# A change to a kernel

A Trainium2 kernel in Tile for eight cores. Each change is traced through the code before it is run; then its result is given, and at the end why.

## The inputs

From the reference program:

~~~python
kernel_name = 'mk_hybrid_d1_jaxref_r8_0c0990'
~~~

The reference program's inputs, by name, type and shape, before any split over the cores:

~~~text
L0_attn_a_x: bfloat16 [32, 256, 128]
L0_attn_a_Wq: bfloat16 [128, 128]
L0_attn_a_bq: bfloat16 [128]
L0_attn_a_Wk: bfloat16 [128, 16]
L0_attn_a_bk: bfloat16 [16]
L0_attn_a_Wv: bfloat16 [128, 16]
L0_attn_a_bv: bfloat16 [16]
L0_attn_a_Wo: bfloat16 [128, 128]
L0_attn_a_bo: bfloat16 [128]
L0_attn_b_Wqkv: bfloat16 [384, 128]
L0_attn_b_Wproj: bfloat16 [128, 128]
L0_attn_b_bproj: bfloat16 [128]
L0_ffn_W_exp: bfloat16 [128, 512]
L0_ffn_b_exp: bfloat16 [512]
L0_ffn_up_weights: bfloat16 [9, 256, 2, 2]
L0_ffn_up_bias: bfloat16 [512]
L0_ffn_down_weights: bfloat16 [9, 256, 2, 2]
L0_ffn_W_con: bfloat16 [512, 128]
L0_ffn_b_con: bfloat16 [128]
L0_ffn_down_bias: bfloat16 [128]
~~~

## The kernel

This version passes the check below. Lines that stand in the diff are not repeated here, as marked.

~~~python
# ... lines 1 to 7 stand in the diff
ALU = mybir.AluOpType
AX = mybir.AxisListType
NB = 4
T = 256
NTOK = NB * T
NEG = -1.0e30
LN_EPS = 1e-5
ATT_EPS = 1e-6
def input_shard_spec():
    return {"L0_attn_a_x": (("core_a", "core_b", "hbm"), None, None)}
def _consts():
    p = np.arange(128)
# ... lines 20 to 33 stand in the diff
    for r in range(4):
        for j in range(4):
            for d in range(8):
                perm[(4 * r + j) * 8 + d, j * 32 + r * 8 + d] = 1.0
    cols["PERM"] = perm
    val = np.ones((128, 4))
    val[0:16, 0] = 0.0
# ... lines 41 to 47 stand in the diff
        o += a.shape[1]
        arrs.append(a)
    return offs, np.concatenate(arrs, axis=1).astype(ml_dtypes.bfloat16)
def _rep():
    r = np.zeros((64, 7, 2, 128))
    for st in range(7):
        s = 1 << st
        for q in range(128):
            r[q % s, st, (q >> st) & 1, q] = 1.0
    return r.astype(ml_dtypes.bfloat16)
def mk(ap, dims, off=0):
    return bass.AP(ap.tensor, ap.offset + off, [list(ap.ap[0])] + [list(d) for d in dims])
def kernel(tc, ins, outs):
    nc = tc.nc
    g = lambda n: ins["L0_" + n][(slice(None),) * len(ins["L0_" + n].shape)]
    x_in = g("attn_a_x")
    out = outs[0][:, :, :]
# ... lines 65 to 75 stand in the diff
            return psB.tile([128, 512], F32, name="bank")
        def bankb():
            return psB.tile([128, 1024], BF, name="bank")
# ... lines 79 to 96 stand in the diff
        wqkv = cp.tile([128, 3, 128], BF, name="wqkv")
# ... lines 98 to 188 stand in the diff
            xcs = wk.tile([128, T], BF, name="xcs")
# ... lines 190 to 221 stand in the diff
                mm(pv[64 * e:64 * e + 64, m * 16:m * 16 + 16], lhsT=XN[b][:, 32 * n:32 * n + 64],
                   rhs=wkv[:, 16:32], start=True, stop=True)
            for e in range(2):
                r_ = slice(64 * e, 64 * e + 64)
# ... lines 226 to 260 stand in the diff
            V.reciprocal(out=ri[:], in_=mk(po[:], [[9, 32]], 8))
            on = wk.tile([128, 32, 8], BF, name="on")
# ... lines 263 to 418 stand in the diff
            S.activation(out=ld[:], in_=pn[:, T:2 * T], func=ACT.Ln, bias=epsc[:])
            rd = wk.tile([128, T], F32, name="rd")
# ... lines 421 to 453 stand in the diff
                base = arm.logical - rank
                phys = [logical_to_physical_core_id(base + r, arm.node_id_4) for r in range(8)]
                masks = [get_dma_mask_from_physical(phys[r], phys[0]) for r in range(8)]
                pa = PhysicalAddress.from_phys(phys[0], node_id=arm.node_id_4)
                if not rank:
# ... lines 459 to 470 stand in the diff
~~~

## The check

Each version is built for the chip and then run in the instruction-level simulator with its race detector on. The run must end, and the outputs must be finite and agree with the reference within bounds. A version can fail by a data race, a semaphore race, a deadlock, NaN or inf, wrong values, a read of memory that it has not written, or a refusal by the build. The simulator fills memory that was never written with NaN and refuses most reads of bytes that still belong to an earlier tile. Tile gives a tile its slot at its first write; tiles of one tag take their slots in the order in which the code first writes them, while other ready work may be reordered; a deadlock over slots is found when the kernel is built. The race detector takes semaphore waits and drains, with what follows from them, as order. Queue order serves between TensorE's matmuls and transposes, except in the row-tile case below; on another engine it does not order a compute instruction's write after an earlier compute instruction's read, whatever the distance. It also counts as data races, when nothing orders them, two engines on one PSUM bank and 32-partition quadrant, reads included; two matmuls from different row tiles of one tiling mode into one bank and quadrant; and two Pool instructions in which different Q7 cores both read or both write the same 16 partitions, the cores being counted from each operand's start partition. A wait on an engine's compute instruction covers its earlier compute instructions. Most reads of SBUF or PSUM bytes last written under another tensor's name are refused, padding included.

## Change 1, to the kernel above

~~~diff
--- before.py
+++ after.py
@@ -1,7 +1,9 @@
 import numpy as np
 import ml_dtypes
 import concourse.bass as bass
+from contextlib import ExitStack
 from concourse import mybir
+from concourse.libnrt import PhysicalAddress, get_dma_mask_from_physical, logical_to_physical_core_id
 BF = mybir.dt.bfloat16
 F32 = mybir.dt.float32
 ACT = mybir.ActivationFunctionType
@@ -20,14 +22,12 @@
     cols = {}
     cols["I"] = np.eye(128)
     cols["C"] = np.eye(128) - 1.0 / 128
-    u = p % 64
-    t = np.arange(32)
-    ok = (u[:, None] >= t[None, :]) & (u[:, None] < t[None, :] + 32)
-    cols["MB"] = np.where(ok, 0.0, NEG)
+    cols["I4"] = (p[:, None] % 32 == p[None, :] % 32).astype(np.float64)
     ta = p % 32
     ua = np.arange(64)
     ok = (ua[None, :] >= ta[:, None]) & (ua[None, :] < ta[:, None] + 32)
-    cols["MA"] = np.where(ok, 0.0, NEG)
+    ma = np.where(ok, 0.0, NEG)
+    cols["MA"] = np.concatenate([ma, ma], axis=1)
     bm = (p[:, None] // 8 == p[None, :] // 8).astype(np.float64)
     cols["BM"] = np.concatenate([bm, bm], axis=1)
     perm = np.zeros((128, 128))
@@ -41,7 +41,7 @@
     val[112:128, 3] = 0.0
     cols["VAL"] = val
     cols["OD"] = np.full((128, 1), 1.0 / 128)
-    cols["ONE"] = np.ones((128, 512))
+    cols["SEL"] = (p[:, None] % 4 == np.arange(4)[None, :]).astype(np.float64)
     offs, arrs, o = {}, [], 0
     for k, a in cols.items():
         offs[k] = (o, a.shape[1])
@@ -65,11 +65,20 @@
     V, S, P, PE, SP = nc.vector, nc.scalar, nc.gpsimd, nc.tensor, nc.sync
     offs, carr = _consts()
     ctab = nc.inline_tensor(carr, name="ctab")
-    from contextlib import ExitStack
-    es = ExitStack()
-    with es:
+    def run(gens):
+        live = [[ge, d] for ge, d in gens]
+        while live:
+            for it in list(live):
+                if it[1] > 0:
+                    it[1] -= 1
+                    continue
+                try:
+                    next(it[0])
+                except StopIteration:
+                    live.remove(it)
+    with ExitStack() as es:
         cp = es.enter_context(tc.sbuf_pool(name="cp", bufs=1))
-        wk = es.enter_context(tc.sbuf_pool(name="wk", bufs=2))
+        wk = es.enter_context(tc.sbuf_pool(name="wk", bufs=4))
         psA = es.enter_context(tc.psum_pool(name="psA", bufs=4))
         psB = es.enter_context(tc.psum_pool(name="psB", bufs=4))
         def bank():
@@ -79,18 +88,9 @@
         def sbank():
             return psA.tile([128, 512], F32, name="sbank")
         mm = PE.matmul
-        xt = cp.tile([128, 8, 128], BF, name="xt")
-        xf = x_in.flatten_outer_dims().rearrange("(t p) d -> p t d", p=128)
+        xt = cp.tile([128, NB, 2, 128], BF, name="xt")
+        xf = x_in.rearrange("b (p t) d -> p b t d", t=2)
         cst = cp.tile([128, carr.shape[1]], BF, name="cst")
-        S.dma_start(out=cst[:], in_=ctab[:])
-        SP.dma_start(out=xt[:, 0:2, :], in_=xf[:, 0:2, :])
-        SP.dma_start(out=xt[:, 2:8, :], in_=xf[:, 2:8, :])
-        def cn(name, rows=slice(0, 128)):
-            o, n = offs[name]
-            return cst[rows, o:o + n]
-        I, C, MB, MA, BM, PERM, VAL, OD, ONE = (cn(k) for k in
-            ("I", "C", "MB", "MA", "BM", "PERM", "VAL", "OD", "ONE"))
-        one_row = cn("ONE", slice(0, 1))
         wq = cp.tile([128, 128], BF, name="wq")
         wkv = cp.tile([128, 32], BF, name="wkv")
         wo = cp.tile([128, 128], BF, name="wo")
@@ -98,91 +98,120 @@
         wpr = cp.tile([128, 128], BF, name="wpr")
         wex = cp.tile([128, 512], BF, name="wex")
         wcn = cp.tile([128, 4, 128], BF, name="wcn")
+        rowq = cp.tile([1, 4, 128], BF, name="rowq")
+        rowk = cp.tile([1, 128], BF, name="rowk")
+        rowo = cp.tile([1, 128], BF, name="rowo")
+        rowp = cp.tile([1, 128], BF, name="rowp")
+        row2 = cp.tile([2, 128], BF, name="row2")
+        rowf = cp.tile([8, 128], BF, name="rowf")
+        bvb = cp.tile([128, 16], BF, name="bvb")
+        ones = cp.tile([2, 512], BF, name="ones")
+        P.memset(rowq[:], 0.0)
+        P.memset(rowk[:], 0.0)
+        P.memset(ones[:], 1.0)
+        one_row = ones[0:1, :]
+        SP.dma_start(out=xt[:, 0], in_=xf[:, 0])
         S.dma_start(out=wq[:], in_=g("attn_a_Wq")[:, :])
+        SP.dma_start(out=cst[:], in_=ctab[:])
         S.dma_start(out=wkv[:, 0:16], in_=g("attn_a_Wk")[:, :])
+        SP.dma_start(out=xt[:, 1:4], in_=xf[:, 1:4])
         S.dma_start(out=wkv[:, 16:32], in_=g("attn_a_Wv")[:, :])
-        rows = cp.tile([1, 18, 128], BF, name="rows")
-        P.memset(rows[:], 0.0)
-        P.memset(mk(rows[:, 4, :], [[32, 4]], 8), 1.0)
         bq = g("attn_a_bq")
-        SP.dma_start(out=rows[:, 0:4, :].rearrange("o j (r s) -> o j r s", r=4)[:, :, :, 0:8],
+        SP.dma_start(out=rowq[:].rearrange("o j (r s) -> o j r s", r=4)[:, :, :, 0:8],
                      in_=bq[:].rearrange("(r j d) -> j r d", r=4, j=4).unsqueeze(0))
         bk = g("attn_a_bk")
         for e in range(2):
-            SP.dma_start(out=rows[:, 4, :].rearrange("o (g e s) -> o g e s", g=2, e=2)[:, :, e, 0:8],
+            SP.dma_start(out=rowk[:].rearrange("o (g e s) -> o g e s", g=2, e=2)[:, :, e, 0:8],
                          in_=bk[:].rearrange("(g d) -> g d", g=2).unsqueeze(0))
-        bvb = cp.tile([128, 16], BF, name="bvb")
         SP.dma_start(out=bvb[:], in_=g("attn_a_bv")[:].unsqueeze(0).to_broadcast([128, 16]))
         SP.dma_start(out=wo[:], in_=g("attn_a_Wo")[:, :])
-        SP.dma_start(out=rows[:, 5, :], in_=g("attn_a_bo")[:].unsqueeze(0))
+        SP.dma_start(out=rowo[:], in_=g("attn_a_bo")[:].unsqueeze(0))
+        def cn(name, rows=slice(0, 128)):
+            o, n = offs[name]
+            return cst[rows, o:o + n]
+        I, C, I4, MA, BM, PERM, VAL, OD, SEL = (cn(k) for k in
+            ("I", "C", "I4", "MA", "BM", "PERM", "VAL", "OD", "SEL"))
         rep = cp.tile([64, 7, 2, 128], BF, name="rep")
-        P.dma_start(out=rep[:], in_=nc.inline_tensor(_rep(), name="reptab")[:, :, :, :])
+        SP.dma_start(out=rep[:], in_=nc.inline_tensor(_rep(), name="reptab")[:, :, :, :])
         tabs = {}
         for nm in ("up", "down"):
             w = g("ffn_%s_weights" % nm)
-            for st in range(7):
+            for st in range(6, -1, -1):
                 nb, s = 256 >> st, 1 << st
                 t = cp.tile([s, nb, 4], BF, name="tab_%s%d" % (nm, st))
-                (P if st % 2 else SP).dma_start(out=t[:], in_=w[st].rearrange("(n s) i j -> s n (i j)", s=s))
+                SP.dma_start(out=t[:], in_=w[st].rearrange("(n s) i j -> s n (i j)", s=s))
                 tabs[nm, st] = t
             v7 = cp.tile([128, 2, 4], BF, name="v7_" + nm)
             v8 = cp.tile([128, 2, 4], BF, name="v8_" + nm)
             SP.dma_start(out=v7[:], in_=w[7].rearrange("(n s) i j -> s n (i j)", s=128))
             SP.dma_start(out=v8[:], in_=w[8].rearrange("(n s) i j -> s n (i j)", s=128))
             tabs[nm, 7], tabs[nm, 8] = v7, v8
-        SP.dma_start(out=wex[:], in_=g("ffn_W_exp")[:, :])
+            if nm == "up":
+                SP.dma_start(out=wex[:], in_=g("ffn_W_exp")[:, :])
         SP.dma_start(out=wcn[:], in_=g("ffn_W_con")[:, :].rearrange("(c p) d -> p c d", p=128))
-        SP.dma_start(out=rows[:, 8:12, :], in_=g("ffn_b_exp")[:].rearrange("(c p) -> c p", p=128).unsqueeze(0))
-        SP.dma_start(out=rows[:, 12:16, :], in_=g("ffn_up_bias")[:].rearrange("(c p) -> c p", p=128).unsqueeze(0))
-        SP.dma_start(out=rows[:, 7, :], in_=g("ffn_b_con")[:].unsqueeze(0))
-        SP.dma_start(out=rows[:, 16, :], in_=g("ffn_down_bias")[:].unsqueeze(0))
-        SP.dma_start(out=rows[:, 6, :], in_=g("attn_b_bproj")[:].unsqueeze(0))
+        SP.dma_start(out=rowf[0:4, :], in_=g("ffn_b_exp")[:].rearrange("(c p) -> c p", p=128))
+        SP.dma_start(out=rowf[4:8, :], in_=g("ffn_up_bias")[:].rearrange("(c p) -> c p", p=128))
+        SP.dma_start(out=row2[0:1, :], in_=g("ffn_b_con")[:].unsqueeze(0))
+        SP.dma_start(out=row2[1:2, :], in_=g("ffn_down_bias")[:].unsqueeze(0))
+        SP.dma_start(out=rowp[:], in_=g("attn_b_bproj")[:].unsqueeze(0))
         SP.dma_start(out=wqkv[:], in_=g("attn_b_Wqkv")[:, :].rearrange("(k e) c -> e k c", e=128))
         SP.dma_start(out=wpr[:], in_=g("attn_b_Wproj")[:, :])
-        xT = [cp.tile([128, T], BF, name="xT%d" % b) for b in range(NB)]
-        for b in range(NB):
-            pb = bankb()
-            for t in range(2):
-                PE.transpose(pb[:, t * 128:(t + 1) * 128], xt[:, 2 * b + t, :], I)
-            V.tensor_copy(out=xT[b][:], in_=pb[:, 0:T])
+        xnt = cp.tile([128, NB, 2, 128], BF, name="xnt")
+        mv = cp.tile([128, NB, 2, 2], F32, name="mv")
+        rs1 = cp.tile([128, NB, 2], F32, name="rs1")
+        def ln1(b):
+            for t in range(2):
+                st = wk.tile([128, 6], F32, name="bst")
+                V.bn_stats(out=st[:], in_=xt[:, b, t, :])
+                V.bn_aggr(out=mv[:, b, t, :], in_=st[:])
+            P.tensor_scalar(out=rs1[:, b, :], in0=mv[:, b, :, 1], scalar1=LN_EPS, scalar2=-0.5, op0=ALU.add, op1=ALU.pow)
+        def ln1n(b):
+            for t in range(2):
+                V.tensor_scalar(out=xnt[:, b, t, :], in0=xt[:, b, t, :], scalar1=mv[:, b, t, 0:1],
+                                scalar2=rs1[:, b, t:t + 1], op0=ALU.subtract, op1=ALU.mult)
         wqp = cp.tile([128, 4, 128], BF, name="wqp")
-        V.memset(wqp[:], 0.0)
-        V.tensor_copy(out=mk(wqp[:, 0, :], [[128, 4], [32, 4], [1, 8]]),
-                      in_=mk(wq[:], [[8, 4], [32, 4], [1, 8]]))
         wkp = cp.tile([128, 128], BF, name="wkp")
-        V.memset(wkp[:], 0.0)
-        V.tensor_copy(out=mk(wkp[:], [[64, 2], [32, 2], [1, 8]]),
-                      in_=mk(wkv[:], [[8, 2], [0, 2], [1, 8]]))
-        bcolA = cp.tile([128, 8], F32, name="bcolA")
-        pb = bank()
-        for k in range(6):
-            mm(pb[:, k:k + 1], lhsT=rows[:, k, :], rhs=one_row[:, 0:1], start=True, stop=True)
-        V.tensor_copy(out=bcolA[:, 0:6], in_=pb[:, 0:6])
         Kp = [cp.tile([128, T + 32], BF, name="Kp%d" % b) for b in range(NB)]
         XN = [cp.tile([128, T + 32], BF, name="XN%d" % b) for b in range(NB)]
         V2 = [cp.tile([128, 4, 2, 18], BF, name="V2_%d" % b) for b in range(NB)]
-        bvm = cp.tile([128, 4, 16], BF, name="bvm")
-        V.tensor_tensor(out=bvm[:], in0=mk(bvb[:], [[0, 4], [1, 16]]), in1=mk(VAL, [[1, 4], [0, 16]]), op=ALU.mult)
-        for b in range(NB):
-            V.tensor_copy(out=mk(Kp[b][:], [[T + 16, 2], [1, 16]]), in_=mk(bcolA[:, 4:5], [[0, 2], [0, 16]]))
+        P.memset(wqp[:], 0.0)
+        P.memset(wkp[:], 0.0)
+        mhalf = cp.tile([128, 2], F32, name="mhalf")
+        P.memset(mhalf[:], -0.5)
+        ln1(0)
+        def presets(b):
             P.memset(mk(XN[b][:], [[T + 16, 2], [1, 16]]), 0.0)
+            P.memset(mk(Kp[b][:], [[T + 16, 2], [1, 16]]), 0.0)
             P.memset(V2[b][:], 0.0)
             P.memset(mk(V2[b][0:64], [[18, 8]], 8), 1.0)
             P.memset(mk(V2[b][64:128], [[18, 8]], 17), 1.0)
-        kpz = cp.tile([128, 1], F32, name="kpz")
+        presets(0)
+        V.tensor_copy(out=mk(wqp[:, 0, :], [[128, 4], [32, 4], [1, 8]]),
+                      in_=mk(wq[:], [[8, 4], [32, 4], [1, 8]]))
+        V.tensor_copy(out=mk(wkp[:], [[64, 2], [32, 2], [1, 8]]),
+                      in_=mk(wkv[:], [[8, 2], [0, 2], [1, 8]]))
+        ln1n(0)
+        for b in range(1, NB):
+            ln1(b)
+            presets(b)
+        bcolA = cp.tile([128, 8], F32, name="bcolA")
+        bvm = cp.tile([128, 4, 16], BF, name="bvm")
         wop = cp.tile([128, 128], BF, name="wop")
-        pb = bank()
-        mm(pb[:, 0:128], lhsT=PERM, rhs=wo[:], start=True, stop=True)
-        V.tensor_copy(out=wop[:], in_=pb[:, 0:128])
-        augk = cp.tile([1, 128], BF, name="augk")
-        P.memset(augk[:], 0.0)
-        P.memset(mk(augk[:], [[32, 4]], 8), 1.0)
-        pb = bank()
-        mm(pb[:, 0:32], lhsT=augk[:], rhs=one_row[:, 0:32], start=True, stop=True)
-        for b in range(NB):
-            V.tensor_copy(out=mk(Kp[b][:], [[T + 16, 2], [1, 16]]), in_=mk(pb[:, 0:32], [[16, 2], [1, 16]]))
-        mhalf = cp.tile([128, 2], F32, name="mhalf")
-        P.memset(mhalf[:], -0.5)
+        m1 = cp.tile([128, 1], F32, name="m1")
+        P.memset(m1[:], -1.0)
+        epsc = cp.tile([128, 1], F32, name="epsc")
+        P.memset(epsc[:], ATT_EPS)
+        def setup_a():
+            pb = bank()
+            for k in range(4):
+                mm(pb[:, k:k + 1], lhsT=rowq[:, k, :], rhs=one_row[:, 0:1], start=True, stop=True)
+            mm(pb[:, 4:5], lhsT=rowk[:], rhs=one_row[:, 0:1], start=True, stop=True)
+            V.tensor_copy(out=bcolA[:, 0:5], in_=pb[:, 0:5])
+            V.tensor_tensor(out=bvm[:], in0=mk(bvb[:], [[0, 4], [1, 16]]), in1=mk(VAL, [[1, 4], [0, 16]]), op=ALU.mult)
+        def setup_o():
+            pb = bank()
+            mm(pb[:, 0:128], lhsT=PERM, rhs=wo[:], start=True, stop=True)
+            S.copy(out=wop[:], in_=pb[:, 0:128])
         def layernorm(xTb, xn_out):
             p1 = bank()
             mm(p1[:, 0:T], lhsT=C, rhs=xTb, start=True, stop=True)
@@ -190,32 +219,57 @@
             S.copy(out=xcs[:], in_=p1[:, 0:T])
             sq = wk.tile([128, T], BF, name="sq")
             V.tensor_tensor(out=sq[:], in0=xcs[:], in1=xcs[:], op=ALU.mult)
+            yield
             p2 = bank()
             for t in range(2):
-                mm(p2[:, T + t:T + t + 1], lhsT=sq[:, t * 128:(t + 1) * 128], rhs=OD, start=True, stop=True)
+                mm(p2[:, t:t + 1], lhsT=sq[:, t * 128:(t + 1) * 128], rhs=OD, start=True, stop=True)
             vv = wk.tile([128, 2], F32, name="vv")
-            V.tensor_scalar(out=vv[:], in0=p2[:, T:T + 2], scalar1=LN_EPS, scalar2=None, op0=ALU.add)
+            V.tensor_scalar(out=vv[:], in0=p2[:, 0:2], scalar1=LN_EPS, scalar2=None, op0=ALU.add)
             rs = wk.tile([128, 2], BF, name="rs")
             P.tensor_tensor(out=rs[:], in0=vv[:], in1=mhalf[:], op=ALU.pow)
+            yield
+            yield
             p3 = bank()
             for t in range(2):
                 mm(p3[:, t * 128:(t + 1) * 128], lhsT=mk(rs[:, t:t + 1], [[0, 128]]), rhs=I, start=True, stop=True)
             V.tensor_tensor(out=xn_out, in0=xcs[:], in1=p3[:, 0:T], op=ALU.mult)
+            yield
         x1 = [cp.tile([128, T], BF, name="x1_%d" % b) for b in range(NB)]
+        x2 = [cp.tile([128, T], BF, name="x2_%d" % b) for b in range(NB)]
+        x3 = [cp.tile([128, T], BF, name="x3_%d" % b) for b in range(NB)]
+        xn1 = [cp.tile([128, T], BF, name="xn1_%d" % b) for b in range(NB)]
+        xn2 = [cp.tile([128, T], BF, name="xn2_%d" % b) for b in range(NB)]
+        xn3 = [cp.tile([128, T], BF, name="xn3_%d" % b) for b in range(NB)]
+        yo = cp.tile([128, NB, 2, 128], BF, name="yo")
         def attn_a(b):
+            if b:
+                ln1n(b)
+            pb = bankb()
+            for t in range(2):
+                PE.transpose(mk(pb[:], [[2, 128]], t), xnt[:, b, t, :], I)
             xn = XN[b][:, 16:16 + T]
-            layernorm(xT[b][:], xn)
+            S.copy(out=xn, in_=pb[:, 0:T])
+            if b == 0:
+                setup_a()
+            yield
             Q = wk.tile([128, 1024], BF, name="Q")
             for h in range(2):
                 pq = bank()
                 for j in range(2):
                     mm(pq[:, j * T:(j + 1) * T], lhsT=wqp[:, 2 * h + j, :], rhs=xn, start=True, stop=True)
-                V.tensor_tensor(out=mk(Q[:], [[32, 2], [128, 8], [1, 32]], 64 * h),
-                                in0=mk(pq[:], [[T, 2], [32, 8], [1, 32]]),
-                                in1=mk(bcolA[:, 2 * h:2 * h + 1], [[1, 2], [0, 8], [0, 32]]), op=ALU.add)
+                if h == 0:
+                    V.tensor_tensor(out=mk(Q[:], [[32, 2], [128, 8], [1, 32]], 64 * h),
+                                    in0=mk(pq[:], [[T, 2], [32, 8], [1, 32]]),
+                                    in1=mk(bcolA[:, 2 * h:2 * h + 1], [[1, 2], [0, 8], [0, 32]]), op=ALU.add)
+                else:
+                    for j in range(2):
+                        S.activation(out=mk(Q[:], [[128, 8], [1, 32]], 64 * h + 32 * j),
+                                     in_=mk(pq[:], [[32, 8], [1, 32]], j * T), func=ACT.Identity,
+                                     bias=bcolA[:, 2 * h + j:2 * h + j + 1])
             pk = bank()
             mm(pk[:, 0:T], lhsT=wkp[:], rhs=xn, start=True, stop=True)
             S.activation(out=Kp[b][:, 16:16 + T], in_=pk[:, 0:T], func=ACT.Identity, bias=bcolA[:, 4:5])
+            yield
             pv = bank()
             for n in range(8):
                 m, e = n // 2, n % 2
@@ -226,35 +280,45 @@
                 V.tensor_tensor(out=mk(V2[b][r_], [[36, 4], [18, 2], [1, 8]], 9 * e),
                                 in0=pv[r_, 0:64].rearrange("p (m g d) -> p m g d", m=4, g=2),
                                 in1=bvm[r_].rearrange("p m (g d) -> p m g d", g=2), op=ALU.add)
+            if b == 0:
+                setup_o()
             mx = wk.tile([128, 4, 8], BF, name="mx")
-            for r in range(4):
-                pa = sbank()
-                mm(pa[:], lhsT=I, rhs=mk(MA, [[0, 8], [1, 64]]), start=True, stop=True)
-                rr = slice(32 * r, 32 * r + 32)
+            rr = [slice(32 * r, 32 * r + 32) for r in range(4)]
+            for h in range(2):
+                yield
+                R2 = (2 * h, 2 * h + 1)
+                pa = {r: sbank() for r in R2}
+                for r in R2:
+                    mm(pa[r][:], lhsT=I4[rr[r], :], rhs=mk(MA[rr[r], :], [[0, 8], [1, 64]]), start=True, stop=True)
                 for n in range(8):
-                    mm(pa[:, n * 64:(n + 1) * 64], lhsT=Q[rr, 128 * n:128 * n + 128],
-                       rhs=Kp[b][rr, 32 * n:32 * n + 64], start=False, stop=True, skip_group_check=True)
-                V.tensor_reduce(out=mx[:, r, :], in_=pa[:].rearrange("p (n u) -> p n u", n=8),
-                                axis=AX.X, op=ALU.max, negate=True)
-            pt = bankb()
-            PE.transpose(pt[0:32, 0:128], mx[:].rearrange("p r n -> p (r n)"), I)
-            mT = wk.tile([32, 128], BF, name="mT")
-            V.tensor_copy(out=mT[:], in_=pt[0:32, 0:128])
-            for r in range(4):
-                SP.dma_start(out=Q[32 * r + 8:32 * r + 9, :], in_=mT[8 * r:8 * r + 8, :])
+                    for r in R2:
+                        mm(pa[r][:, n * 64:(n + 1) * 64], lhsT=Q[rr[r], 128 * n:128 * n + 128],
+                           rhs=Kp[b][rr[r], 32 * n:32 * n + 64], start=False, stop=True, skip_group_check=True)
+                for r in R2:
+                    V.tensor_reduce(out=mx[:, r, :], in_=pa[r][:].rearrange("p (n u) -> p n u", n=8),
+                                    axis=AX.X, op=ALU.max, negate=True)
             PT = wk.tile([128, 4, 512], BF, name="PT")
-            for r in range(4):
-                ps = sbank()
-                mm(ps[:], lhsT=I, rhs=mk(MB, [[0, 16], [1, 32]]), start=True, stop=True)
-                rr = slice(32 * r, 32 * r + 32)
+            for h in range(2):
+                yield
+                R2 = (2 * h, 2 * h + 1)
+                ps = {r: sbank() for r in R2}
+                for r in R2:
+                    mm(ps[r][:], lhsT=MA[rr[r], :], rhs=mk(I4[rr[r], :], [[0, 4], [1, 128]]), start=True, stop=True)
                 for n in range(8):
                     m, e = n // 2, n % 2
-                    mm(ps[64 * e:64 * e + 64, m * 128:(m + 1) * 128], lhsT=Kp[b][rr, 32 * n:32 * n + 64],
-                       rhs=Q[rr, 128 * n:128 * n + 128], start=False, stop=True, skip_group_check=True)
-                S.activation(out=PT[:, r, :], in_=ps[:], func=ACT.Exp)
+                    for r in R2:
+                        mm(ps[r][64 * e:64 * e + 64, m * 128:(m + 1) * 128], lhsT=Kp[b][rr[r], 32 * n:32 * n + 64],
+                           rhs=Q[rr[r], 128 * n:128 * n + 128], start=False, stop=True, skip_group_check=True)
+                for r in R2:
+                    for n in range(8):
+                        m, e = n // 2, n % 2
+                        mm(ps[r][64 * e:64 * e + 64, m * 128:(m + 1) * 128], lhsT=mk(mx[:, r, n:n + 1], [[0, 64]]),
+                           rhs=I, start=False, stop=True, skip_group_check=True)
+                    S.activation(out=PT[:, r, :], in_=ps[r][:], func=ACT.Exp)
+            yield
             po = bank()
-            for m in range(4):
-                for r in range(4):
+            for r in range(4):
+                for m in range(4):
                     mm(mk(po[:], [[36, 2], [1, 9]], m * 72 + r * 9), lhsT=PT[:, r, m * 128:(m + 1) * 128],
                        rhs=V2[b][:, m, r // 2, :], start=True, stop=True)
             ri = wk.tile([128, 32], F32, name="ri")
@@ -263,156 +327,173 @@
             V.tensor_tensor(out=on[:], in0=mk(po[:], [[9, 32], [1, 8]]), in1=mk(ri[:], [[1, 32], [0, 8]]), op=ALU.mult)
             oT = wk.tile([128, T], BF, name="oT")
             V.transpose(out=oT[:], in_=on[:].rearrange("p n d -> p (n d)"))
+            yield
             py = bank()
-            mm(py[:, 0:T], lhsT=wop[:], rhs=oT[:], start=True, stop=False)
-            mm(py[:, 0:T], lhsT=I, rhs=xT[b][:], start=False, stop=True)
-            S.activation(out=x1[b][:], in_=py[:, 0:T], func=ACT.Identity, bias=bcolA[:, 5:6])
-        for b in range(NB):
-            attn_a(b)
-        Gm = {}
-        for nm in ("up", "down"):
-            f0, f1 = bank(), bank()
-            o = 0
-            F = {}
-            for st in range(7):
-                nb, s = 256 >> st, 1 << st
-                dst = f0[:] if st == 0 else f1[:, o:o + 2 * nb]
-                for i in range(2):
-                    mm(dst, lhsT=rep[0:s, st, i, :], rhs=tabs[nm, st][:, :, 2 * i:2 * i + 2],
-                       start=(i == 0), stop=(i == 1))
-                F[st] = dst
-                if st:
-                    o += 2 * nb
-            gp = wk.tile([128, 8], BF, name="gst6")
-            V.tensor_copy(out=gp[:], in_=F[6])
-            for st in range(5, -1, -1):
-                n = 256 >> st
-                gn = cp.tile([128, 512], BF, name="G_" + nm) if st == 0 else wk.tile([128, 2 * n], BF, name="gst%d" % st)
-                V.tensor_tensor(out=gn[:].rearrange("p (n j) -> p n j", j=2), in0=F[st].rearrange("p (n j) -> p n j", j=2),
-                                in1=mk(gp[:], [[1, n], [0, 2]]), op=ALU.mult)
-                gp = gn
-            Gm[nm] = gp
-        Vc = {}
-        for nm in ("up", "down"):
-            vc = cp.tile([128, 2, 2, 2, 2], BF, name="Vc_" + nm)
-            for c1o in range(2):
-                P.tensor_tensor(out=vc[:, c1o], in0=mk(tabs[nm, 8][:], [[4, 2], [1, 2], [0, 2]], 2 * c1o),
-                                in1=mk(tabs[nm, 7][:], [[2, 2], [4, 2], [1, 2]]), op=ALU.mult)
-            Vc[nm] = vc
-        bcolB = cp.tile([128, 16], F32, name="bcolB")
-        pb = bank()
-        for k, src in enumerate((8, 9, 10, 11, 12, 13, 14, 15, 6)):
-            mm(pb[:, k:k + 1], lhsT=rows[:, src, :], rhs=one_row[:, 0:1], start=True, stop=True)
-        mm(pb[:, 9:10], lhsT=rows[:, 7, :], rhs=one_row[:, 0:1], start=True, stop=False)
-        mm(pb[:, 9:10], lhsT=rows[:, 16, :], rhs=one_row[:, 0:1], start=False, stop=True)
-        V.tensor_copy(out=bcolB[:, 0:10], in_=pb[:, 0:10])
-        bex = cp.tile([128, 4], BF, name="bex")
-        V.tensor_copy(out=bex[:], in_=bcolB[:, 0:4])
-        wexT = cp.tile([128, 4, 128], BF, name="wexT")
-        pb = bankb()
-        for c in range(4):
-            PE.transpose(pb[:, c * 128:(c + 1) * 128], wex[:, c * 128:(c + 1) * 128], I)
-        S.copy(out=wexT[:].rearrange("p c d -> p (c d)"), in_=pb[:, 0:512])
-        muT = cp.tile([128, 4, 128], BF, name="muT")
-        pb = bankb()
-        for c in range(4):
-            PE.transpose(pb[:, c * 128:(c + 1) * 128], Gm["up"][:, c * 128:(c + 1) * 128], I)
-        S.copy(out=muT[:].rearrange("p c d -> p (c d)"), in_=pb[:, 0:512])
-        R = cp.tile([128, 4, 128], BF, name="R")
-        pb, pb2 = bank(), bank()
-        for c in range(4):
-            mm(pb[:, c * 128:(c + 1) * 128], lhsT=muT[:, c, :], rhs=wexT[:, c, :], start=True, stop=True)
-            mm(pb2[:, c:c + 1], lhsT=muT[:, c, :], rhs=bex[:, c:c + 1], start=True, stop=True)
-        S.copy(out=R[:].rearrange("p c d -> p (c d)"), in_=pb[:])
-        rb = cp.tile([128, 4], F32, name="rb")
-        V.tensor_copy(out=rb[:], in_=pb2[:, 0:4])
-        b1 = cp.tile([128, 4], F32, name="b1")
-        b1t = cp.tile([128, 4, 4], F32, name="b1t")
-        V.tensor_tensor(out=b1t[:], in0=Vc["up"][:].rearrange("p a b c d -> p (a b) (c d)"),
-                        in1=mk(rb[:], [[0, 4], [1, 4]]), op=ALU.mult)
-        V.tensor_reduce(out=b1[:], in_=b1t[:], axis=AX.X, op=ALU.add)
-        V.tensor_tensor(out=b1[:], in0=b1[:], in1=bcolB[:, 4:8], op=ALU.add)
-        Du = cp.tile([128, 4, 4, 128], BF, name="Du")
-        Wd = cp.tile([128, 4, 4, 128], BF, name="Wd")
-        for c in range(4):
-            P.tensor_tensor(out=Du[:, c], in0=mk(I, [[0, 4], [1, 128]]),
-                            in1=mk(Vc["up"][:], [[4, 4], [0, 128]], c), op=ALU.mult)
-        for c in range(4):
-            P.tensor_tensor(out=Wd[:, c], in0=mk(wcn[:, c, :], [[0, 4], [1, 128]]),
-                            in1=mk(Vc["down"][:], [[1, 4], [0, 128]], 4 * c), op=ALU.mult)
-        W1 = cp.tile([128, 512], BF, name="W1")
-        pb = bank()
-        for c in range(4):
-            mm(pb[:], lhsT=R[:, c, :], rhs=Du[:, c].rearrange("p a b -> p (a b)"), start=(c == 0), stop=(c == 3))
-        S.copy(out=W1[:], in_=pb[:])
-        W2 = cp.tile([128, 4, 128], BF, name="W2")
-        pb = bank()
-        for c in range(4):
-            for co in range(4):
-                mm(pb[:, c * 128:(c + 1) * 128], lhsT=Gm["down"][:, c * 128:(c + 1) * 128], rhs=Wd[:, co, c, :],
-                   start=(co == 0), stop=(co == 3))
-        S.copy(out=W2[:].rearrange("p c d -> p (c d)"), in_=pb[:])
-        wqkvT = cp.tile([128, 3, 128], BF, name="wqkvT")
-        wprT = cp.tile([128, 128], BF, name="wprT")
-        pb = bankb()
-        for k in range(3):
-            PE.transpose(pb[:, k * 128:(k + 1) * 128], wqkv[:, k, :], I)
-        PE.transpose(pb[:, 384:512], wpr[:], I)
-        S.copy(out=wqkvT[:].rearrange("p c d -> p (c d)"), in_=pb[:, 0:384])
-        S.copy(out=wprT[:], in_=pb[:, 384:512])
-        x2 = [cp.tile([128, T], BF, name="x2_%d" % b) for b in range(NB)]
-        x3 = [cp.tile([128, T], BF, name="x3_%d" % b) for b in range(NB)]
-        yo = cp.tile([128, 8, 128], BF, name="yo")
+            mm(py[:, 0:T], lhsT=rowo[:], rhs=one_row[:, 0:T], start=True, stop=True)
+            for t in range(2):
+                mm(mk(py[:], [[2, 128]], t), lhsT=xt[:, b, t, :], rhs=I, start=False, stop=True, skip_group_check=True)
+            mm(py[:, 0:T], lhsT=wop[:], rhs=oT[:], start=False, stop=True, skip_group_check=True)
+            S.copy(out=x1[b][:], in_=py[:, 0:T])
+            yield
+            yield from layernorm(x1[b][:], xn1[b][:])
+        W = {}
+        def prep():
+            Gm, Vc = {}, {}
+            for nm in ("up", "down"):
+                vc = cp.tile([128, 2, 2, 2, 2], BF, name="Vc_" + nm)
+                for c1o in range(2):
+                    P.tensor_tensor(out=vc[:, c1o], in0=mk(tabs[nm, 8][:], [[4, 2], [1, 2], [0, 2]], 2 * c1o),
+                                    in1=mk(tabs[nm, 7][:], [[2, 2], [4, 2], [1, 2]]), op=ALU.mult)
+                Vc[nm] = vc
+            for nm in ("up", "down"):
+                f0, f1 = bank(), bank()
+                o = 0
+                F = {}
+                for st in range(6, -1, -1):
+                    nb, s = 256 >> st, 1 << st
+                    dst = f0[:] if st == 0 else f1[:, o:o + 2 * nb]
+                    for i in range(2):
+                        mm(dst, lhsT=rep[0:s, st, i, :], rhs=tabs[nm, st][:, :, 2 * i:2 * i + 2],
+                           start=(i == 0), stop=(i == 1))
+                    F[st] = dst
+                    if st:
+                        o += 2 * nb
+                gp = wk.tile([128, 8], BF, name="gst6")
+                V.tensor_copy(out=gp[:], in_=F[6])
+                for st in range(5, -1, -1):
+                    n = 256 >> st
+                    gn = cp.tile([128, 512], BF, name="G_" + nm) if st == 0 else wk.tile([128, 2 * n], BF, name="gst%d" % st)
+                    V.tensor_tensor(out=gn[:].rearrange("p (n j) -> p n j", j=2), in0=F[st].rearrange("p (n j) -> p n j", j=2),
+                                    in1=mk(gp[:], [[1, n], [0, 2]]), op=ALU.mult)
+                    gp = gn
+                Gm[nm] = gp
+                yield
+            Du = cp.tile([128, 4, 4, 128], BF, name="Du")
+            Wd = cp.tile([128, 4, 4, 128], BF, name="Wd")
+            for c in range(4):
+                P.tensor_tensor(out=Du[:, c], in0=mk(I, [[0, 4], [1, 128]]),
+                                in1=mk(Vc["up"][:], [[4, 4], [0, 128]], c), op=ALU.mult)
+                yield
+            for c in range(4):
+                P.tensor_tensor(out=Wd[:, c], in0=mk(wcn[:, c, :], [[0, 4], [1, 128]]),
+                                in1=mk(Vc["down"][:], [[1, 4], [0, 128]], 4 * c), op=ALU.mult)
+                yield
+            bcolB = cp.tile([128, 8], F32, name="bcolB")
+            pb = bankb()
+            PE.transpose(pb[:, 0:8], rowf[:], I[0:8, 0:8])
+            V.tensor_copy(out=bcolB[:], in_=pb[:, 0:8])
+            bex = cp.tile([128, 4], BF, name="bex")
+            V.tensor_copy(out=bex[:], in_=pb[:, 0:4])
+            wexT = cp.tile([128, 4, 128], BF, name="wexT")
+            pb = bankb()
+            for c in range(4):
+                PE.transpose(pb[:, c * 128:(c + 1) * 128], wex[:, c * 128:(c + 1) * 128], I)
+            S.copy(out=wexT[:].rearrange("p c d -> p (c d)"), in_=pb[:, 0:512])
+            yield
+            muT = cp.tile([128, 4, 128], BF, name="muT")
+            pb = bankb()
+            for c in range(4):
+                PE.transpose(pb[:, c * 128:(c + 1) * 128], Gm["up"][:, c * 128:(c + 1) * 128], I)
+            S.copy(out=muT[:].rearrange("p c d -> p (c d)"), in_=pb[:, 0:512])
+            yield
+            R = cp.tile([128, 4, 128], BF, name="R")
+            pb, pb2 = bank(), bank()
+            for c in range(4):
+                mm(pb[:, c * 128:(c + 1) * 128], lhsT=muT[:, c, :], rhs=wexT[:, c, :], start=True, stop=True)
+                mm(pb2[:, c:c + 1], lhsT=muT[:, c, :], rhs=bex[:, c:c + 1], start=True, stop=True)
+            S.copy(out=R[:].rearrange("p c d -> p (c d)"), in_=pb[:])
+            rb = cp.tile([128, 4], F32, name="rb")
+            V.tensor_copy(out=rb[:], in_=pb2[:, 0:4])
+            yield
+            b1 = cp.tile([128, 4], F32, name="b1")
+            b1t = cp.tile([128, 4, 4], F32, name="b1t")
+            V.tensor_tensor(out=b1t[:], in0=Vc["up"][:].rearrange("p a b c d -> p (a b) (c d)"),
+                            in1=mk(rb[:], [[0, 4], [1, 4]]), op=ALU.mult)
+            V.tensor_reduce(out=b1[:], in_=b1t[:], axis=AX.X, op=ALU.add)
+            V.tensor_tensor(out=b1[:], in0=b1[:], in1=bcolB[:, 4:8], op=ALU.add)
+            b1hl = cp.tile([128, 8], BF, name="b1hl")
+            V.tensor_copy(out=b1hl[:, 0:4], in_=b1[:])
+            V.tensor_tensor(out=b1hl[:, 4:8], in0=b1[:], in1=b1hl[:, 0:4], op=ALU.subtract)
+            W1 = cp.tile([128, 512], BF, name="W1")
+            pb = bank()
+            for c in range(4):
+                mm(pb[:], lhsT=R[:, c, :], rhs=Du[:, c].rearrange("p a b -> p (a b)"), start=(c == 0), stop=(c == 3))
+            S.copy(out=W1[:], in_=pb[:])
+            yield
+            b1T = cp.tile([8, 128], BF, name="b1T")
+            pb = bankb()
+            PE.transpose(pb[0:8, 0:128], b1hl[:], I)
+            V.tensor_copy(out=b1T[:], in_=pb[0:8, 0:128])
+            yield
+            W2 = cp.tile([128, 4, 128], BF, name="W2")
+            pb = bank()
+            for c in range(4):
+                for co in range(4):
+                    mm(pb[:, c * 128:(c + 1) * 128], lhsT=Gm["down"][:, c * 128:(c + 1) * 128], rhs=Wd[:, co, c, :],
+                       start=(co == 0), stop=(co == 3))
+            S.copy(out=W2[:].rearrange("p c d -> p (c d)"), in_=pb[:])
+            yield
+            wqkvT = cp.tile([128, 3, 128], BF, name="wqkvT")
+            wprT = cp.tile([128, 128], BF, name="wprT")
+            pb = bankb()
+            for k in range(3):
+                PE.transpose(pb[:, k * 128:(k + 1) * 128], wqkv[:, k, :], I)
+            PE.transpose(pb[:, 384:512], wpr[:], I)
+            S.copy(out=wqkvT[:].rearrange("p c d -> p (c d)"), in_=pb[:, 0:384])
+            S.copy(out=wprT[:], in_=pb[:, 384:512])
+            W.update(W1=W1, W2=W2, b1T=b1T, wqkvT=wqkvT, wprT=wprT)
         vext = [cp.tile([128, 2, 256], BF, name="vext%d" % b) for b in range(NB)]
         for b in range(NB):
             P.memset(vext[b][:, :, 128:256], 1.0)
-        def ffn_h(xin):
-            xn = wk.tile([128, T], BF, name="xnf")
-            layernorm(xin, xn[:])
+        every = cp.tile([128, NB, 7, 256], BF, name="every")
+        P.memset(every[:], 0.0)
+        def ffn_h(xn):
             G = wk.tile([128, 4, T], BF, name="Gf")
             for h in range(2):
                 ph = sbank()
                 for j in range(2):
                     c = 2 * h + j
-                    mm(ph[:, j * T:(j + 1) * T], lhsT=W1[:, c * 128:(c + 1) * 128], rhs=xn[:], start=True, stop=True)
-                for j in range(2):
-                    c = 2 * h + j
-                    S.activation(out=G[:, c, :], in_=ph[:, j * T:(j + 1) * T], func=ACT.Gelu, bias=b1[:, c:c + 1])
+                    o = ph[:, j * T:(j + 1) * T]
+                    mm(o, lhsT=W["b1T"][:], rhs=mk(SEL[0:8, c:c + 1], [[0, T]]), start=True, stop=False)
+                    mm(o, lhsT=W["W1"][:, c * 128:(c + 1) * 128], rhs=xn, start=False, stop=True)
+                S.activation(out=G[:, 2 * h:2 * h + 2, :].rearrange("p c t -> p (c t)"), in_=ph[:], func=ACT.Gelu)
             return G
         def ffn1(b):
-            G = ffn_h(x1[b][:])
+            G = ffn_h(xn1[b][:])
+            yield
             py = bank()
-            mm(py[:, 0:T], lhsT=I, rhs=x1[b][:], start=True, stop=False)
-            for c in range(4):
-                mm(py[:, 0:T], lhsT=W2[:, c, :], rhs=G[:, c, :], start=False, stop=(c == 3))
-            V.tensor_scalar(out=x2[b][:], in0=py[:, 0:T], scalar1=bcolB[:, 9:10], scalar2=None, op0=ALU.add)
-        m1 = cp.tile([128, 1], F32, name="m1")
-        P.memset(m1[:], -1.0)
-        epsc = cp.tile([128, 1], F32, name="epsc")
-        P.memset(epsc[:], ATT_EPS)
+            o = py[:, 0:T]
+            mm(o, lhsT=row2[:], rhs=ones[:, 0:T], start=True, stop=False)
+            mm(o, lhsT=I, rhs=x1[b][:], start=False, stop=False)
+            for c in range(4):
+                mm(o, lhsT=W["W2"][:, c, :], rhs=G[:, c, :], start=False, stop=(c == 3))
+            V.tensor_copy(out=x2[b][:], in_=o)
+            yield
+            yield from layernorm(x2[b][:], xn2[b][:])
         def attn_b(b):
-            xn = wk.tile([128, T], BF, name="xnb")
-            layernorm(x2[b][:], xn[:])
+            xn = xn2[b]
             pq, pv = bank(), bank()
             mm(pq[:], lhsT=one_row[:, 0:128], rhs=one_row[:], start=True, stop=True)
-            mm(pq[:, 0:T], lhsT=wqkvT[:, 0, :], rhs=xn[:], start=False, stop=True, skip_group_check=True)
-            for t in range(2):
-                mm(pq[:, T + t * 128:T + (t + 1) * 128], lhsT=xn[:, t * 128:(t + 1) * 128], rhs=wqkvT[:, 1, :],
+            mm(pq[:, 0:T], lhsT=W["wqkvT"][:, 0, :], rhs=xn[:], start=False, stop=True, skip_group_check=True)
+            for t in range(2):
+                mm(pq[:, T + t * 128:T + (t + 1) * 128], lhsT=xn[:, t * 128:(t + 1) * 128], rhs=W["wqkvT"][:, 1, :],
                    start=False, stop=True, skip_group_check=True)
-                mm(pv[:, t * 128:(t + 1) * 128], lhsT=xn[:, t * 128:(t + 1) * 128], rhs=wqkvT[:, 2, :],
+                mm(pv[:, t * 128:(t + 1) * 128], lhsT=xn[:, t * 128:(t + 1) * 128], rhs=W["wqkvT"][:, 2, :],
                    start=True, stop=True)
             ee = wk.tile([128, 512], BF, name="ee")
             S.activation(out=ee[:], in_=pq[:], func=ACT.Exp, bias=m1[:])
             ph = wk.tile([128, 512], BF, name="phi")
             V.scalar_tensor_tensor(out=ph[:], in0=ee[:], scalar=1.0, in1=pq[:], op0=ALU.min, op1=ALU.max)
-            V.tensor_copy(out=vext[b][:, :, 0:128], in_=pv[:, 0:T].rearrange("p (t e) -> p t e", t=2))
+            S.copy(out=vext[b][:, :, 0:128], in_=pv[:, 0:T].rearrange("p (t e) -> p t e", t=2))
+            yield
             pkv = bank()
             for t in range(2):
                 mm(pkv[:, 0:256], lhsT=ph[:, T + t * 128:T + (t + 1) * 128], rhs=vext[b][:, t, :],
                    start=(t == 0), stop=(t == 1))
             kv = wk.tile([128, 256], BF, name="kv")
             V.tensor_tensor(out=kv[:], in0=pkv[:, 0:256], in1=BM, op=ALU.mult)
-            pn = bank()
+            yield
+            pn = sbank()
             mm(pn[:, T:2 * T], lhsT=kv[:, 128:256], rhs=ph[:, 0:T], start=True, stop=True)
             mm(pn[:, 0:T], lhsT=kv[:, 0:128], rhs=ph[:, 0:T], start=True, stop=True)
             ld = wk.tile([128, T], F32, name="ld")
@@ -421,33 +502,29 @@
             S.activation(out=rd[:], in_=ld[:], func=ACT.Exp, scale=-1.0)
             ob = wk.tile([128, T], BF, name="ob")
             V.tensor_tensor(out=ob[:], in0=pn[:, 0:T], in1=rd[:], op=ALU.mult)
+            yield
             py = bank()
-            mm(py[:, 0:T], lhsT=I, rhs=x2[b][:], start=True, stop=False)
-            mm(py[:, 0:T], lhsT=wprT[:], rhs=ob[:], start=False, stop=True)
-            V.tensor_scalar(out=x3[b][:], in0=py[:, 0:T], scalar1=bcolB[:, 8:9], scalar2=None, op0=ALU.add)
-        ycb = cp.tile([1, 128], BF, name="ycb")
+            mm(py[:, 0:T], lhsT=rowp[:], rhs=one_row[:, 0:T], start=True, stop=False)
+            mm(py[:, 0:T], lhsT=I, rhs=x2[b][:], start=False, stop=False)
+            mm(py[:, 0:T], lhsT=W["wprT"][:], rhs=ob[:], start=False, stop=True)
+            V.tensor_copy(out=x3[b][:], in_=py[:, 0:T])
+            yield
+            yield from layernorm(x3[b][:], xn3[b][:])
         def ffn2(b):
-            G = ffn_h(x3[b][:])
+            G = ffn_h(xn3[b][:])
+            yield
             py = bank()
             for t in range(2):
                 o = py[:, t * 128:(t + 1) * 128]
-                ts = slice(t * 128, (t + 1) * 128)
-                mm(o, lhsT=x3[b][:, ts], rhs=I, start=True, stop=False)
-                mm(o, lhsT=one_row[:, 0:128], rhs=rows[:, 7, :], start=False, stop=False)
-                mm(o, lhsT=one_row[:, 0:128], rhs=rows[:, 16, :], start=False, stop=False)
+                mm(o, lhsT=ones[:, 0:128], rhs=row2[:], start=True, stop=False)
+                mm(o, lhsT=mk(x3[b][:], [[2, 128]], t), rhs=I, start=False, stop=False)
                 for c in range(4):
-                    mm(o, lhsT=G[:, c, ts], rhs=W2[:, c, :], start=False, stop=(c == 3))
-            V.tensor_copy(out=yo[:, 2 * b:2 * b + 2, :], in_=py[:, 0:T].rearrange("p (t d) -> p t d", t=2))
-        for b in range(NB):
-            ffn1(b)
-        for b in range(NB):
-            attn_b(b)
-        for b in range(NB):
-            ffn2(b)
-        every = cp.tile([128, NB, 7, 256], BF, name="every")
-        P.memset(every[:], 0.0)
-        yof = yo[:].rearrange("p t d -> p (t d)")
-        from concourse.libnrt import PhysicalAddress, get_dma_mask_from_physical, logical_to_physical_core_id
+                    mm(o, lhsT=mk(G[:, c, :], [[2, 128]], t), rhs=W["W2"][:, c, :], start=False, stop=(c == 3))
+            V.tensor_copy(out=yo[:, b].rearrange("p t d -> p (t d)"), in_=py[:, 0:T])
+        run([(attn_a(0), 0), (prep(), 1), (attn_a(1), 2), (attn_a(2), 4), (attn_a(3), 6)])
+        run([(ffn1(b), 0) for b in range(NB)])
+        run([(attn_b(b), 0) for b in range(NB)])
+        run([(ffn2(b), 0) for b in range(NB)])
         with tc.collective(replica_groups=[list(range(8))], shared_outs=[every[:]], sems=NB) as cc:
             for arm in tc.SwitchCoreId([mybir.EngineType.Pool], n=128):
                 rank = arm.logical % 8
@@ -459,12 +536,12 @@
                     cc.wait_entry_barrier(synchronizes=[every[:]])
                 for b in range(NB):
                     if rank:
-                        cc.remote_dma(every[:, b, rank - 1, :], yof[:, b * 256:(b + 1) * 256], remote_sem=cc.sems[b],
-                                      pid=pa.pnc, routing_id=pa.rid, dma_engine_mask=masks[rank])
+                        cc.remote_dma(every[:, b, rank - 1, :], yo[:, b].rearrange("p t d -> p (t d)"),
+                                      remote_sem=cc.sems[b], pid=pa.pnc, routing_id=pa.rid, dma_engine_mask=masks[rank])
                     else:
                         cc.wait_inc(cc.sems[b], sum(bin(m).count("1") for m in masks[1:]), acquire=[every[:, b]])
-        of = out.flatten_outer_dims().rearrange("(r t p) d -> p r t d", r=8, p=128)
+        of = out.rearrange("(r b) (p t) d -> p b r (t d)", r=8, t=2)
         for b in range(NB):
-            SP.dma_start(out=of[:, 0, 2 * b:2 * b + 2], in_=yo[:, 2 * b:2 * b + 2, :])
-            for r in range(1, 8):
-                (SP if r % 2 else S).dma_start(out=of[:, r, 2 * b:2 * b + 2], in_=every[:, b, r - 1, :].rearrange("p (t d) -> p t d", t=2))
+            SP.dma_start(out=of[:, b, 0], in_=yo[:, b].rearrange("p t d -> p (t d)"))
+        for b in range(NB):
+            (SP if b % 2 else S).dma_start(out=of[:, b, 1:8], in_=every[:, b])
~~~

### Trace

1. Hunks in order.
   - Imports: `ExitStack` and the libnrt names move up.
   - `_consts`: `I4` replaces `MB`, `MA` widens to 128 columns, `SEL` replaces `ONE`.
   - Pools: `run` round-robins generators; `wk` goes from 2 to 4 buffers; psA and psB stay at 4 banks each.
   - `xt` becomes [128, 4, 2, 128] with token 2p+t. `rows` splits into `rowq`, `rowk`, `rowo`, `rowp`, `row2`, `rowf`. DMAs move to SP.
   - The first layernorm uses `bn_stats` into `xnt`. `Kp` padding and row 8 become zero.
   - `layernorm` gains yields.
   - `attn_a`: strided transposes, row tiles paired in two banks, and the max added by matmul instead of the `mT` DMA.
   - `prep` becomes a generator, and `b1` is added through `b1T` and `SEL`.
   - FFN and attn_b biases go through matmul; `pn` moves to psA; the output layout becomes (p t).

2. Constants. `ok` for `MA` has shape [128, 64], and doubled it is 128 columns. `lhsT=I4[rr[r], :]` against `MA[rr[r], :]` sums 32 rows: output row p receives MA[p%32, u]. Q columns are 128n+64h+32j+t, so p%32 = t, the right mask row. For `ps` the operands swap: output (u, q) is MA[q%32, u%64]. `SEL[0:8, c]` selects rows c and c+4, which is high plus low of `b1`. All values agree.

3. Do paired row tiles meet in a bank? For h=0, `pa[0]` and `pa[1]` are separate `sbank` tiles, so two banks, and so are `pa[2]` and `pa[3]` for h=1. Within `pa[r]` every matmul uses rows 32r to 32r+31. In `ps[r]` the later matmuls with `lhsT=mk(mx[:, r, n:n+1], [[0, 64]])` span K=128, a different tiling mode, so they are not two row tiles of one mode. The opening `start=True` matmul covers 128 partitions and 512 columns, hence all bits are set and later `start=False` matmuls add. This closes.

4. Max shift. The matmul gives sum over k of mx[k,r,n]·I[k,q] = mx[q,r,n], with `negate=True` already applied. The old row 8 of Q and Kp carried the same value. Now `P.memset(rowk[:], 0.0)` and the zeroed `wkp` leave row 8 at zero, so nothing is added twice. Padding is zeroed by `P.memset(mk(Kp[b][:], [[T + 16, 2], [1, 16]]), 0.0)`.

5. Slots. Does any bank stay live over a yield? `p1`, `p2`, `p3`, `pq`, `pk`, `pv`, `po`, `py`, `f0/f1` and `pb/pb2` are each written and read before the next yield. `Q`, `mx`, `PT`, `xcs` do cross yields, but at most four generators hold them and `wk` has 4 slots. `ri`, `on` stay inside a segment. No cycle over slots appears.

6. First writes of new names. `setup_a` fills `bcolA` and `bvm` in attn_a(0)'s first segment, before any use. `setup_o` fills `wop` two segments later, before its `py`. `prep` ends in `W.update`, inside the first `run`, before `ffn1`. `rowf[0:4]`, `rowf[4:8]`, `row2[0:1]`, `row2[1:2]` are covered by DMA. All are written.

7. New operands. `P.tensor_scalar` works on SBUF only (`mv`, `rs1`). `ln1n` passes two fp32 pointer scalars, one dtype as the Vector page requires. `S.copy` from PSUM to SBUF is legal. These close.

8. Token order. `xf = x_in.rearrange("b (p t) d -> p b t d", t=2)` places token 2p+t at partition p. To restore natural order, attn_a issues `PE.transpose(mk(pb[:], [[2, 128]], t), xnt[:, b, t, :], I)` and reads `S.copy(out=xn, in_=pb[:, 0:T])`. `pb` is `bankb()`, bf16, so this is a 2-byte transpose with an output step of 2 elements, 4 bytes. Does each element land where the pattern says?
   - The Trainium skill's PSUM page states that a transpose of 1- or 2-byte elements writes two slots as one 4-byte word, the word of the first slot's address; the second slot takes the other half whatever its own address. It names a stepped output as one whose elements land elsewhere.
   - t=0: slot 0 addresses column 0 and slot 1 column 2. Word 0 receives both, in columns 0 and 1. Slots 2 and 3 address columns 4 and 6; both land in 4 and 5. The last pair, slots 126 and 127, lands in 252 and 253.
   - t=1: slot 0 addresses column 1, so word 0 again: column 1 receives it and column 0 receives slot 1. The last pair lands in 253 and 252.
   - Columns 2, 3, 6, 7, up to 254, 255 receive nothing, and t=1 overwrites t=0.

   The old code wrote `pb[:, t * 128:(t + 1) * 128]`, unit step, where pairs are aligned words. No later line fills the gaps before the `S.copy`.

9. What does the copy then read? For b=0 `pb` is the first psB tile written, so half its first 256 columns hold bytes never written in this kernel, and the simulator fills such memory with NaN. `xn` feeds `pq`, `pk` and `pv`, so the damage would reach every output. This is a real fault on every schedule, if the transposes run as the page describes.

10. The other interleaves. `mm(mk(py[:], [[2, 128]], t), lhsT=xt[:, b, t, :], rhs=I, ...)` is a matmul into fp32, where each stepped element is a whole word; it lands at 2q+t. `ffn2` reads `mk(x3[b][:], [[2, 128]], t)`, a stepped SBUF read, and `yo[p, b, t]` matches `of`'s (p t). Only the bf16 transpose is affected.

11. PSUM sharing of readers. `pq` in attn_b is read by ScalarE, then by VectorE through `ee`; `pn` by ScalarE, then by VectorE through `rd`. Data dependences order both.

12. Collective. `every` is zeroed earlier, but `cc.wait_entry_barrier(synchronizes=[every[:]])` still stands, `remote_dma` sends 256 elements per batch as before, and `acquire=[every[:, b]]` precedes the loads out.

13. Weighing. Banks, slots, masks and biases close. The one fault is the stepped 2-byte transpose: it leaves alternate pairs of columns unwritten, and `S.copy` reads them in attn_a(0)'s first segment, ahead of any output comparison. A read of unwritten PSUM is the expected first failure, with NaN following from it. What remains open is whether the strided pattern is executed by pairs, as the page measured, or element by element, in which case the version would pass.

Verdict before the run: it reads memory that it has not written, or goes out of bounds (chance of passing: 38 in 100).

### Result

The version was refused by the build.

~~~text
AssertionError: tensor_scalar on nc.gpsimd: op0=add and op1=pow must each be one of bypass, add, subtract, mult, max, min, is_equal, is_gt, is_ge, is_le, is_lt, the Pool engine's TENSOR_SCALAR op set (neuron-cc: NCC_IXCG966 "Instruction engine check failed (Pool)"; a bit-vector op pair is a Vector-engine-only form there, NCC_IBIR766). not_equal and the bit-vector ops run on nc.vector.tensor_scalar; divide, pow, mod and abs_max on neither engine's tensor_scalar
~~~

## Trying a fix

The message refuses a `tensor_scalar` on `nc.gpsimd` whose ops are `add` and `pow`, because `pow` is outside the Pool engine's TENSOR_SCALAR set. Change 1 brings it in at `P.tensor_scalar(out=rs1[:, b, :], ..., op0=ALU.add, op1=ALU.pow)` inside `ln1`, first built by `ln1(0)`. Step 7 looked only at the memory of `mv` and `rs1`, not at the op set. The same message says `pow` runs on neither engine's `tensor_scalar`, so moving the line to Vector is no cure. A repair must supply (variance + `LN_EPS`) to the power -0.5 in legal forms. `layernorm` already has them: a Vector `tensor_scalar` add, then a Pool `tensor_tensor` pow against `mhalf`, which is set before `ln1(0)`. No other printed `tensor_scalar` uses `pow`.

~~~diff
--- before.py
+++ after.py
@@ -165,5 +165,7 @@
                 V.bn_stats(out=st[:], in_=xt[:, b, t, :])
                 V.bn_aggr(out=mv[:, b, t, :], in_=st[:])
-            P.tensor_scalar(out=rs1[:, b, :], in0=mv[:, b, :, 1], scalar1=LN_EPS, scalar2=-0.5, op0=ALU.add, op1=ALU.pow)
+            va = wk.tile([128, 2], F32, name="va")
+            V.tensor_scalar(out=va[:], in0=mv[:, b, :, 1], scalar1=LN_EPS, scalar2=None, op0=ALU.add)
+            P.tensor_tensor(out=rs1[:, b, :], in0=va[:], in1=mhalf[:], op=ALU.pow)
         def ln1n(b):
             for t in range(2):
~~~

Both new instructions have forms that the passing kernel used, with equal [128, 2] fp32 shapes, and `va` takes 8 bytes of data per partition in each of four slots before padding. The refused form is gone. The larger risk is the fault that the refusal hid: the stepped bf16 transposes of step 8. If the simulator writes them in pairs, half the columns that `S.copy` reads stay unwritten. That risk makes failure somewhat likelier than passing. Chance of passing: 42 in 100.

The patched version stopped with an error in the simulator.

~~~text
concourse.bass_interp.WorkerFailure: Worker process crashed during simulation: 1 (exit code 1), 2 (exit code 1), 3 (exit code 1), 4 (exit code 1), 5 (exit code 1), 6 (exit code 1), 7 (exit code 1), 8 (exit code 1)
Worker 1 raised ValueError: I-309: a transpose of bfloat16 elements into bank_308 with access pattern [[1024, 128], [2, 128]] ([step in elements, count], the partitions first). The tensor engine writes 2-byte slots (a 1-byte element takes a whole slot) two at a time, as one aligned 4-byte word, so some of these elements would land at other addresses than the pattern gives. Use one run of adjacent slots, or runs of an even number of adjacent slots that each start on a 4-byte boundary.
(The other workers' errors are in this exception's `raised`, and on stderr.)
~~~

### A second try, on top of the first

The first try's cause was right and its patch held: the build no longer refuses, and the fault of step 8, which the refusal hid, now shows. I-309 is a bfloat16 transpose into `bank_308` with pattern [[1024, 128], [2, 128]], which is `PE.transpose(mk(pb[:], [[2, 128]], t), xnt[:, b, t, :], I)` in `attn_a`. Its 128 slots stand 2 elements, 4 bytes, apart, so the second slot of each pair would go into the first one's word. A repair that keeps the bfloat16 transpose must give it adjacent slots and still deliver token 2q+t in order. Writing block t at columns 128t to 128t+127 does the first. The ScalarE copy can do the second, reading column 128t+q into column 16+2q+t of `XN[b]`. The other stepped PSUM output, into `py`, is an fp32 matmul.

~~~diff
--- before.py
+++ after.py
@@ -249,7 +249,7 @@
             pb = bankb()
             for t in range(2):
-                PE.transpose(mk(pb[:], [[2, 128]], t), xnt[:, b, t, :], I)
+                PE.transpose(pb[:, t * 128:(t + 1) * 128], xnt[:, b, t, :], I)
             xn = XN[b][:, 16:16 + T]
-            S.copy(out=xn, in_=pb[:, 0:T])
+            S.copy(out=mk(XN[b][:], [[2, 128], [1, 2]], 16), in_=mk(pb[:], [[1, 128], [128, 2]]))
             if b == 0:
                 setup_a()
~~~

Each transpose now has one run of 128 adjacent slots starting at byte 0 or 256, the form of the earlier kernel. The copy covers all 256 columns on both sides, 16 to 271 of `XN[b]`, with both access patterns shaped 128 by 2, so every byte read is written and the token order holds. No slot or bank is added. What remains is a fault further on, in the row-tile pairs, the bias matmuls or the collective, which no run has yet reached. Chance of passing: 77 in 100.

The patched version passed the check.

The pass confirms that nothing behind the build's refusal and I-309 fails the check; the patched version was not run on a chip. The patch cures both faults. It gives up the one-instruction Pool form and leaves the token interleave to the `S.copy` instead of the transposes. Two copies, one for each `t`, could also have restored the token order. "The other stepped PSUM output, into `py`" is false: `mk(po[:], [[36, 2], [1, 9]], m * 72 + r * 9)` is stepped too, also in fp32.

## Why change 1 failed

The deciding rule comes from the build: on Pool each op of a `tensor_scalar` must be in the instruction's own set, and `pow` is outside it. The earlier kernel was protected because `layernorm` used its `tensor_scalar` for the add alone and took the power in a Pool `tensor_tensor`. A separate `tensor_scalar` with `pow` would have been refused too.

The second fault's rule is the one on the Trainium skill's PSUM page that step 8 quotes. The simulator enforces it by refusing the access pattern outright, before any element is misplaced. The unit-step transposes of the earlier kernel kept every pair in one aligned word.

On a chip. The build refuses this version, so no program exists and nothing reaches a chip.

The trace in hindsight. Step 7 went wrong. It cleared the call with "`P.tensor_scalar` works on SBUF only (`mv`, `rs1`)", testing the memory and never the op pair. The printed code held a warning: `layernorm` splits the same formula, with a whole tile of -0.5 made for it. The new line fused what that code keeps apart, which called for a check of the op set.

Steps 8 and 9 rightly found a second fault in the stepped transposes, and the first try's run showed it once the refusal was gone. It did not show as step 13 expected: the simulator refused the pattern itself, so no read of unwritten memory and no NaN was reported. The patched version keeps the transposes and makes them unit-step.

Step 13 carried the error of step 7 on. The transpose was not "the one fault" or the first failure. Nor would the version pass "element by element", because the build refuses the `tensor_scalar` either way.

To carry over. When a change puts one or two operations into a `tensor_scalar`, check each op against the set that this instruction allows on its engine, not only the operands' memory; `pow`, legal here in Pool's `tensor_tensor`, is refused in the `tensor_scalar` of both Pool and Vector.
